# A change to a kernel

A Trainium2 kernel in raw Bass. Each change is traced through the code before it is run; then its result is given, and at the end why.

## The inputs

From the reference program:

~~~python
kernel_name = 'mk_gnn_resnorm_d1_gnn_r32_19520d'
_drawn_inputs = setup_inputs
def setup_inputs(seed: int=0):
    np.random.seed(seed)
    _w = jnp.asarray
    def _rec_inputs():
        import jax
        import jax.numpy as jnp
        _gk = jax.random.key(seed)
        x = -0.0008691 + 1 * jax.random.normal(jax.random.fold_in(_gk, 1), (3125, 64), jnp.float32)
        _s = jax.random.randint(jax.random.fold_in(_gk, 2), (25000,), 0, 3125, jnp.int32)
        _d = jax.random.randint(jax.random.fold_in(_gk, 3), (25000,), 0, 3125, jnp.int32)
        _loop = jnp.arange(3125, dtype=jnp.int32)
        src = jnp.concatenate([_s, _d, _loop])
        dst = jnp.concatenate([_d, _s, _loop])
        _o = jnp.argsort(dst, stable=True)
        src = src[_o]
        dst = dst[_o]
        edge_attr_8 = -0.000153872 + 1.00011 * jax.random.normal(jax.random.fold_in(_gk, 12), (53125, 8), jnp.float32)
        return (x, src, dst, edge_attr_8)
    x, src, dst, edge_attr_8 = _rec_inputs()
    def _L0_gnn_setup():
        import jax, jax.numpy as jnp
        import numpy as np
        N_NODES = 625
        N_EDGES = 31250
        C = 64
        H = 64
        N_BASIS = 8
        key = jax.random.key(seed)
        ks = jax.random.split(key, 10)
        def glorot(k, shape):
            fan_in, fan_out = (shape[0], shape[1])
            lim = np.sqrt(6.0 / (fan_in + fan_out)).astype(np.float32)
            return jax.random.uniform(k, shape, jnp.float32, -lim, lim)
        return {'p': jax.random.normal(ks[0], (N_NODES, C), jnp.float32), 'idx_i': jax.random.randint(ks[1], (N_EDGES,), 0, N_NODES), 'idx_j': jax.random.randint(ks[2], (N_EDGES,), 0, N_NODES), 'basis': jax.random.normal(ks[3], (N_EDGES, N_BASIS), jnp.float32), 'pp_W': glorot(ks[4], (C, C)), 'pp_b': jnp.zeros((C,), jnp.float32), 'pi_W1': glorot(ks[5], (2 * C, H)), 'pi_b1': jnp.zeros((H,), jnp.float32), 'pi_W2': glorot(ks[6], (H, H * N_BASIS)), 'ii_W': glorot(ks[7], (H, C)), 'ii_b': jnp.zeros((C,), jnp.float32)}
    _L0_gnn_all = _L0_gnn_setup()
    _L0_gnn_in = {k: v for k, v in _L0_gnn_all.items() if k in ('pp_W', 'pp_b', 'pi_W1', 'pi_b1', 'pi_W2', 'ii_W', 'ii_b')}
    del _L0_gnn_all
    return {'x': x, 'src': src, 'dst': dst, 'edge_attr_8': edge_attr_8, 'L0_gnn_pp_W': _L0_gnn_in['pp_W'], 'L0_gnn_pp_b': _L0_gnn_in['pp_b'], 'L0_gnn_pi_W1': _L0_gnn_in['pi_W1'], 'L0_gnn_pi_b1': _L0_gnn_in['pi_b1'], 'L0_gnn_pi_W2': _L0_gnn_in['pi_W2'], 'L0_gnn_ii_W': _L0_gnn_in['ii_W'], 'L0_gnn_ii_b': _L0_gnn_in['ii_b']}
def setup_inputs(seed=0):
    import zlib
    import numpy as np
    out = dict(_drawn_inputs(seed))
    spreads = {'L0_gnn_pp_b': (0.0, 0.1), 'L0_gnn_pi_b1': (0.0, 0.1), 'L0_gnn_ii_b': (0.0, 0.1)}
    factors = {}
    for name, (base, spread) in spreads.items():
        noise = np.random.default_rng([zlib.crc32(name.encode()), seed]).standard_normal(out[name].shape)
        drawn = base * np.exp(spread * noise) if base else spread * noise
        out[name] = jnp.asarray(drawn.astype(out[name].dtype))
    for name, factor in factors.items():
        out[name] = (out[name] * factor).astype(out[name].dtype)
    return out
~~~

## The kernel

This version passes the check below.

~~~python
import concourse.bass as bass
from concourse import mybir
from contextlib import ExitStack
F32 = mybir.dt.float32
F16 = mybir.dt.float16
BF16 = mybir.dt.bfloat16
I32 = mybir.dt.int32
U32 = mybir.dt.uint32
ALU = mybir.AluOpType
ACT = mybir.ActivationFunctionType
AX = mybir.AxisListType
def gnn_residual_norm_kernel(nc, x, src, dst, basis, pp_w, pp_b, pi_w1, pi_b1, pi_w2, ii_w, ii_b, out):
    P = 128
    N, C = x.shape
    E = src.shape[0]
    NB = basis.shape[1]
    H = ii_w.shape[0]
    EPP = E // P
    TAIL = E - P * EPP
    TG = 4
    TA = 3
    TILES = EPP + 1
    GROUPS = TILES // TG
    assert TILES % (2 * TG) == 0 and TAIL <= P and C == H == 64
    HALF = (N + 1) // 2 + 1
    REST = N - HALF
    SB_COLS = HALF // 4
    assert HALF % 4 == 0 and SB_COLS <= 512
    BLK = -(-HALF // P)
    FULL = HALF // BLK
    HTAIL = (HALF - FULL * BLK, REST - FULL * BLK)
    USED = FULL + 1
    assert all(0 < n < BLK for n in HTAIL) and 96 <= FULL < P
    TABLE_CHUNKS = ((0, 6), (6, BLK))
    assert max(HTAIL) <= 6
    CHUNKS = [(lo, min(lo + 4, BLK)) for lo in range(0, BLK, 4)]
    a_table = nc.dram_tensor("a_table", (N, H), F32, kind="Internal").ap()
    b_table = nc.dram_tensor("b_table", (N, H), F32, kind="Internal").ap()
    ctx = ExitStack()
    with ctx:
        def sb(name, shape, dt=F32):
            return ctx.enter_context(nc.sbuf_tensor(name, shape, dt))
        def sem(name):
            return ctx.enter_context(nc.semaphore(name))
        bank = [ctx.enter_context(nc.psum_tensor(f"bank{i}", [P, 512], F32)) for i in range(8)]
        sums_ps = bank[0:4]
        hv_ps = bank[4:6]
        turn_ps = bank[6:8]
        index = sb("index", [P, 2, TILES], I32)
        basis_sb = sb("basis_sb", [P, TILES, NB])
        x_sb = sb("x_sb", [P, 2, BLK, C])
        w_diag = sb("w_diag", [P, 2, C])
        w1_diag = sb("w1_diag", [P, 2, 2, H])
        b1_row = sb("b1_row", [P, 2, 2, H])
        ppb_col = sb("ppb_col", [P, 1])
        w2_sb = sb("w2_sb", [H, H * NB])
        iib_row = sb("iib_row", [P, C])
        iiw_sb = sb("iiw_sb", [H, C])
        ident = sb("ident", [P, P])
        node_i = sb("node_i", [P, HALF], I32)
        node_row = sb("node_row", [P, HALF], F16)
        x_pairs = sb("x_pairs", [P, BLK, 2, C])
        x_turned = sb("x_turned", [P, BLK * P])
        p1_turned = sb("p1_turned", [P, BLK * P])
        ab_sb = sb("ab_sb", [P, 2, 2, BLK, H])
        ident16 = sb("ident16", [P, P], F16)
        w2_turned = sb("w2_turned", [H, NB, 2, H])
        v_f = sb("v_f", [P, NB * C])
        v_parts = sb("v_parts", [P, 2, NB * C], F16)
        zeros = sb("zeros", [P, 512], BF16)
        src_f = sb("src_f", [P, TILES])
        upper = sb("upper", [P, TILES])
        place = sb("place", [P, TILES, 3], I32)
        stage = sb("stage", [P, 2, 2, TG], I32)
        rows = sb("rows", [P, 2, 2, TG, H])
        basis_g = sb("basis_g", [P, 2, TG, NB])
        place_g = sb("place_g", [P, 2, TG, 3], I32)
        h_sb = sb("h_sb", [P, 2, TG, H])
        h_parts = sb("h_parts", [P, 2, TG, 2, H], F16)
        h_turned = sb("h_turned", [P, 2, TG, P], F16)
        prod = sb("prod", [P, 2, TG, NB + 1, C])
        z_sb = sb("z_sb", [P, 2, TG, C])
        msg = sb("msg", [P, 2, TG, C])
        split = sb("split", [P, 2, TG, 2, C], F16)
        parts = sb("parts", [P, 2, TG, 2, 2, C], F16)
        onehot = sb("onehot", [P, 2, TG, HALF], F16)
        agg = sb("agg", [P, USED * BLK])
        y = sb("y", [P, 2, BLK, C])
        sq = sb("sq", [P, 2, BLK, C])
        x_sum = sb("x_sum", [P, 2, BLK])
        xc = sb("xc", [P, 2, BLK, C])
        centre = sb("centre", [P, P])
        mean_of = sb("mean_of", [P, P])
        var = sb("var", [P, 2, BLK])
        std = sb("std", [P, 2, BLK])
        rstd = sb("rstd", [P, 2, BLK])
        eps = sb("eps", [P, 1])
        root_eps = sb("root_eps", [P, 1])
        s_index = sem("s_index")
        s_basis = sem("s_basis")
        s_iib = sem("s_iib")
        s_x = sem("s_x")
        s_w = sem("s_w")
        s_w1 = sem("s_w1")
        s_w2 = sem("s_w2")
        s_pre = sem("s_pre")
        s_xclear = sem("s_xclear")
        s_wclear = sem("s_wclear")
        s_ident = sem("s_ident")
        s_iota = sem("s_iota")
        s_dve = sem("s_dve")
        s_pairs = sem("s_pairs")
        s_xt = sem("s_xt")
        s_xc = sem("s_xc")
        s_p1 = sem("s_p1")
        s_th = sem("s_th")
        s_ab = sem("s_ab")
        s_abc = sem("s_abc")
        s_w2t = sem("s_w2t")
        s_w2c = sem("s_w2c")
        s_v = sem("s_v")
        s_vc = sem("s_vc")
        s_tables = sem("s_tables")
        staged = sem("staged")
        pool_turns = sem("pool_turns")
        gathered = [sem("gathered0"), sem("gathered1")]
        h_added = sem("h_added")
        h_high = sem("h_high")
        h_ready = sem("h_ready")
        h_transposed = sem("h_transposed")
        h_copied = sem("h_copied")
        hv_ready = sem("hv_ready")
        act_products = sem("act_products")
        dve_products = sem("dve_products")
        z_ready = sem("z_ready")
        activated = sem("activated")
        placed = sem("placed")
        rest_ready = sem("rest_ready")
        parts_ready = sem("parts_ready")
        onehot_ready = sem("onehot_ready")
        scattered = sem("scattered")
        sums_done = sem("sums_done")
        agg_ready = sem("agg_ready")
        agg_turned = sem("agg_turned")
        y_ready = sem("y_ready")
        s_centre = sem("s_centre")
        squared = sem("squared")
        y_var = sem("y_var")
        y_std = sem("y_std")
        y_rstd = sem("y_rstd")
        normed = sem("normed")
        stored = sem("stored")
        block = ctx.enter_context(nc.Block())
        def by_partition(t):
            return [t[h * HALF:h * HALF + FULL * BLK, :].rearrange("(p j) c -> p j c", j=BLK) for h in range(2)]
        def last_nodes(t, h):
            lo = h * HALF + FULL * BLK
            return t[lo:lo + HTAIL[h], :].rearrange("(o j) c -> o j c", o=1)
        def write_table(eng, table, i):
            for lo, hi in TABLE_CHUNKS:
                eng.wait_ge(s_abc, (hi + 1) // 2)
                for h, whole in enumerate(by_partition(table)):
                    eng.dma_start(whole[:, lo:hi, :], ab_sb[0:FULL, i, h, lo:hi, :]).then_inc(s_tables, 16)
                    if lo == 0:
                        eng.dma_start(last_nodes(table, h), ab_sb[FULL:USED, i, h, 0:HTAIL[h], :]).then_inc(s_tables, 16)
        N_TABLES = 16 * 2 * 2 * (len(TABLE_CHUNKS) + 1)
        @block.sync
        def _(sp):
            for h, whole in enumerate(by_partition(x)):
                sp.dma_start(x_sb[0:96, h, :, :], whole[0:96, :, :]).then_inc(s_x, 16)
            sp.wait_ge(s_xclear, 1)
            for h, whole in enumerate(by_partition(x)):
                sp.dma_start(x_sb[96:FULL, h, :, :], whole[96:FULL, :, :]).then_inc(s_x, 16)
                sp.dma_start(x_sb[FULL:USED, h, 0:HTAIL[h], :], last_nodes(x, h)).then_inc(s_x, 16)
            sp.wait_ge(s_pre, 1)
            for i, v in enumerate((src, dst)):
                sp.dma_start(index[:, i, 0:EPP], v[0:P * EPP].rearrange("(p t) -> p t", t=EPP)).then_inc(s_index, 16)
                sp.dma_start(index[0:TAIL, i, EPP:TILES], v[P * EPP:E].rearrange("(p t) -> p t", t=1)).then_inc(s_index, 16)
            write_table(sp, a_table, 0)
            sp.dma_start(basis_sb[:, 0:EPP, :], basis[0:P * EPP, :].rearrange("(p t) b -> p t b", t=EPP)).then_inc(s_basis, 16)
            sp.dma_start(basis_sb[0:TAIL, EPP, :], basis[P * EPP:E, :]).then_inc(s_basis, 16)
            for q, (lo, hi) in enumerate(CHUNKS):
                sp.wait_ge(normed, q + 1)
                for h, whole in enumerate(by_partition(out)):
                    sp.dma_start(whole[:, lo:hi, :], y[0:FULL, h, lo:hi, :]).then_inc(stored, 16)
                    if lo == 0:
                        sp.dma_start(last_nodes(out, h), y[FULL:USED, h, 0:HTAIL[h], :]).then_inc(stored, 16)
            sp.wait_ge(stored, 16 * (2 * len(CHUNKS) + 2))
        @block.gpsimd
        def _(pool):
            pool.memset(w_diag[:, :, :], 0.0)
            pool.memset(w1_diag[:, :, :, :], 0.0)
            pool.memset(b1_row[:, :, :, :], 0.0).then_inc(s_wclear, 1)
            pool.memset(ident[:, :], 0.0).then_inc(s_ident, 1)
            pool.wait_ge(s_ident, 1)
            pool.affine_select(out=ident[:, :], in_=ident[:, :], compare_op=ALU.not_equal, fill=1.0,
                               base=0, pattern=[[-1, P]], channel_multiplier=1).then_inc(s_ident, 1)
            pool.iota(node_i[:, :], pattern=[[1, HALF]], base=0, channel_multiplier=0).then_inc(s_iota, 1)
            def gather(g, slot, first):
                pool.wait_ge(staged, g + 1)
                if not first:
                    pool.wait_ge(h_added, g - 1)
                pool.sem_inc(pool_turns, 1)
                for t in range(TG):
                    for i, table in enumerate((a_table, b_table)):
                        pool.indirect_dma_start(
                            rows[:, slot, i, t, :], None, table[:, :],
                            bass.IndirectOffsetOnAxis(stage[:, slot, i, t:t + 1].bitcast(U32), 0)
                        ).then_inc(gathered[slot], 16)
            pool.wait_ge(s_tables, N_TABLES)
            gather(0, 0, True)
            gather(1, 1, True)
            with pool.Fori(1, GROUPS // 2) as i:
                gather(2 * i, 0, False)
                gather(2 * i + 1, 1, False)
        @block.vector
        def _(dve):
            v = nc.vector
            step = [0]
            def chain(inst):
                step[0] += 1
                inst.then_inc(s_dve, 1)
                dve.wait_ge(s_dve, step[0])
            v.memset(x_sb[96:P, :, :, :], 0.0).then_inc(s_xclear, 1)
            v.memset(index[:, :, EPP:TILES], 0)
            v.memset(basis_sb[:, EPP, :], 0.0).then_inc(s_pre, 1)
            v.memset(place[:, EPP:TILES, :], 0)
            v.memset(zeros[:, :], 0.0)
            v.memset(eps[:, :], 1e-5)
            v.memset(agg[:, HALF:USED * BLK], 0.0)
            dve.wait_ge(s_x, 16 * 6)
            for lo, hi in CHUNKS:
                v.tensor_copy(x_pairs[:, lo:hi, :, :].rearrange("p j h c -> p h j c"), x_sb[:, :, lo:hi, :]).then_inc(s_pairs, 1)
            dve.wait_ge(s_ident, 2)
            v.tensor_copy(ident16[:, :], ident[:, :])
            def stage_index(g, slot):
                v.tensor_copy(stage[:, slot, :, :], index[:, :, bass.ds(TG * g, TG)]).then_inc(staged, 1)
            dve.wait_ge(s_index, 16 * 4)
            stage_index(0, 0)
            stage_index(1, 1)
            for b in range(4):
                dve.wait_ge(s_xt, b + 1)
                n = min(512, BLK * P - 512 * b)
                v.tensor_copy(x_turned[:, 512 * b:512 * b + n], bank[b][:, 0:n]).then_inc(s_xc, 1)
            dve.wait_ge(s_w1, 16 * 3)
            for q in range((BLK + 1) // 2):
                dve.wait_ge(s_ab, q + 1)
                k = min(2, BLK - 2 * q)
                v.tensor_tensor(ab_sb[:, :, :, 2 * q:2 * q + k, :].rearrange("p a h j c -> p (a h) j c"),
                                bank[q][:, 0:k * 256].rearrange("p (j n c) -> p n j c", n=4, c=H),
                                b1_row[:, :, :, :].rearrange("p a h c -> p (a h) c").unsqueeze(2).to_broadcast([P, 4, k, H]),
                                ALU.add).then_inc(s_abc, 1)
            dve.wait_ge(s_w2t, 1)
            v.tensor_copy(w2_turned[:, :, :, :],
                          bank[4][0:H, :].rearrange("j (b k) -> j b k", k=H).unsqueeze(2).to_broadcast([H, NB, 2, H])
                          ).then_inc(s_w2c, 1)
            dve.wait_ge(s_v, 1)
            chain(v.tensor_copy(v_f[:, :], bank[5][:, :]))
            chain(v.tensor_copy(v_parts[:, 0, :], v_f[:, :]))
            v.tensor_tensor(v_parts[:, 1, :], v_f[:, :], v_parts[:, 0, :], ALU.subtract).then_inc(s_vc, 1)
            dve.wait_ge(s_iota, 1)
            v.tensor_copy(node_row[:, :], node_i[:, :])
            chain(v.tensor_copy(src_f[:, :], index[:, 0, :]))
            chain(v.tensor_scalar(upper[:, :], src_f[:, :], float(HALF), None, ALU.is_ge))
            for rows_of, cols in ((slice(0, P), slice(0, EPP)), (slice(0, TAIL), slice(EPP, TILES))):
                v.scalar_tensor_tensor(out=place[rows_of, cols, 0].bitcast(F32), in0=upper[rows_of, cols], scalar=-float(HALF),
                                       in1=src_f[rows_of, cols], op0=ALU.mult, op1=ALU.add)
                v.tensor_scalar(place[rows_of, cols, 1], upper[rows_of, cols], -1.0, None, ALU.add)
                last = v.tensor_scalar(place[rows_of, cols, 2], upper[rows_of, cols], -1.0, None, ALU.mult)
            chain(last)
            chain(v.memset(mean_of[:, :], 0.0))
            for h in range(2):
                last = v.memset(mean_of[64 * h:64 * h + 64, C * h:C * h + C], 1.0 / C)
            chain(last)
            v.tensor_tensor(centre[:, :], ident[:, :], mean_of[:, :], ALU.subtract).then_inc(s_centre, 1)
            chain(v.tensor_reduce(x_sum[:, :, :], x_sb[:, :, :, :], axis=AX.X, op=ALU.add))
            chain(v.scalar_tensor_tensor(out=xc[:, :, :, :].rearrange("p h j c -> p (h j) c"),
                                         in0=x_sum[:, :, :].rearrange("p h j -> p (h j)").unsqueeze(2).to_broadcast([P, 2 * BLK, C]),
                                         scalar=-1.0 / C, in1=x_sb[:, :, :, :].rearrange("p h j c -> p (h j) c"),
                                         op0=ALU.mult, op1=ALU.add))
            chain(v.tensor_scalar(xc[:, :, :, :], xc[:, :, :, :], 2.0, None, ALU.mult))
            dve.wait_ge(s_basis, 16 * 2)
            dve.wait_ge(s_iib, 16)
            chain(v.tensor_copy(prod[:, :, :, NB, :].rearrange("p s t c -> p (s t) c"),
                                iib_row[:, :].unsqueeze(1).to_broadcast([P, 2 * TG, C])))
            def take_h(g, pair, slot, stage_next):
                dve.wait_ge(gathered[slot], 2 * TG * 16 * (pair + 1))
                if stage_next:
                    stage_index(g + 2, slot)
                v.tensor_tensor(h_sb[:, slot, :, :], rows[:, slot, 0, :, :], rows[:, slot, 1, :, :],
                                ALU.add).then_inc(h_added, 1)
                v.tensor_copy(basis_g[:, slot, :, :], basis_sb[:, bass.ds(TG * g, TG), :])
                dve.wait_ge(h_added, g + 1)
                v.tensor_copy(h_parts[:, slot, :, 0, :], h_sb[:, slot, :, :]).then_inc(h_high, 1)
                dve.wait_ge(h_high, g + 1)
                v.tensor_tensor(h_parts[:, slot, :, 1, :], h_sb[:, slot, :, :], h_parts[:, slot, :, 0, :],
                                ALU.subtract).then_inc(h_ready, 1)
            def sum_products(g, slot):
                if TA < TG:
                    dve.wait_ge(hv_ready, TG * (g + 1))
                for t in range(TA, TG):
                    v.tensor_tensor(prod[:, slot, t, 0:NB, :], hv_ps[t % 2][:, :].rearrange("p (b c) -> p b c", c=C),
                                    basis_g[:, slot, t, :].unsqueeze(2).to_broadcast([P, NB, C]),
                                    ALU.mult).then_inc(dve_products, 1)
                dve.wait_ge(act_products, TA * (g + 1))
                if TA < TG:
                    dve.wait_ge(dve_products, g + 1)
                v.tensor_reduce(z_sb[:, slot, :, :], prod[:, slot, :, :, :].rearrange("p t b c -> p t c b"),
                                axis=AX.X, op=ALU.add).then_inc(z_ready, 1)
            def scatter_operands(g, slot, first):
                v.tensor_copy(place_g[:, slot, :, :], place[:, bass.ds(TG * g, TG), :]).then_inc(placed, 1)
                dve.wait_ge(placed, g + 1)
                if not first:
                    dve.wait_ge(scattered, TG * (g - 1))
                for t in range(TG):
                    v.tensor_scalar(onehot[:, slot, t, :], node_row[:, :], place_g[:, slot, t, 0:1].bitcast(F32), None,
                                    ALU.is_equal).then_inc(onehot_ready, 1)
                dve.wait_ge(activated, g + 1)
                v.tensor_tensor(split[:, slot, :, 1, :], msg[:, slot, :, :], split[:, slot, :, 0, :],
                                ALU.subtract).then_inc(rest_ready, 1)
                dve.wait_ge(rest_ready, g + 1)
                for part in range(2):
                    last = v.tensor_tensor(parts[:, slot, :, part, :, :].bitcast(I32),
                                           split[:, slot, :, part, :].bitcast(I32).unsqueeze(2).to_broadcast([P, TG, 2, C // 2]),
                                           place_g[:, slot, :, 1:3].unsqueeze(3).to_broadcast([P, TG, 2, C // 2]),
                                           ALU.bitwise_and)
                last.then_inc(parts_ready, 1)
            take_h(0, 0, 0, True)
            for g in (1, 2, 3):
                take_h(g, g // 2, g % 2, True)
                sum_products(g - 1, 1 - g % 2)
                scatter_operands(g - 1, 1 - g % 2, g < 3)
            with dve.Fori(2, GROUPS // 2 - 1) as i:
                for slot in range(2):
                    take_h(2 * i + slot, i, slot, True)
                    sum_products(2 * i + slot - 1, 1 - slot)
                    scatter_operands(2 * i + slot - 1, 1 - slot, False)
            for g in (GROUPS - 2, GROUPS - 1):
                take_h(g, g // 2, g % 2, False)
                sum_products(g - 1, 1 - g % 2)
                scatter_operands(g - 1, 1 - g % 2, False)
            sum_products(GROUPS - 1, 1)
            scatter_operands(GROUPS - 1, 1, False)
            for b in (0, 2):
                dve.wait_ge(sums_done, b + 1)
                v.tensor_copy(agg[:, b * SB_COLS:(b + 1) * SB_COLS], sums_ps[b][:, 0:SB_COLS]).then_inc(agg_ready, 1)
            for q, (lo, hi) in enumerate(CHUNKS):
                dve.wait_ge(agg_turned, q + 1)
                v.tensor_tensor(y[0:USED, :, lo:hi, :], xc[0:USED, :, lo:hi, :],
                                bank[4 + q][0:USED, 0:(hi - lo) * P].rearrange("p (j h c) -> p h j c", h=2, c=C),
                                ALU.add).then_inc(y_ready, 1)
            for q, (lo, hi) in enumerate(CHUNKS):
                dve.wait_ge(squared, q + 1)
                v.tensor_reduce(var[0:USED, :, lo:hi], sq[0:USED, :, lo:hi, :], axis=AX.X, op=ALU.add).then_inc(y_var, 1)
            for q, (lo, hi) in enumerate(CHUNKS):
                dve.wait_ge(y_std, q + 1)
                v.reciprocal(rstd[0:USED, :, lo:hi], std[0:USED, :, lo:hi]).then_inc(y_rstd, 1)
                dve.wait_ge(y_rstd, q + 1)
                v.tensor_tensor(y[0:USED, :, lo:hi, :], y[0:USED, :, lo:hi, :],
                                rstd[0:USED, :, lo:hi].unsqueeze(3).to_broadcast([USED, 2, hi - lo, C]),
                                ALU.mult).then_inc(normed, 1)
        @block.scalar
        def _(act):
            a = nc.scalar
            act.wait_ge(s_wclear, 1)
            for h in range(2):
                part = slice(64 * h, 64 * h + 64)
                act.dma_start(w_diag[part, h, :], pp_w[:, :]).then_inc(s_w, 16)
                act.dma_start(ppb_col[part, :], pp_b.rearrange("(p o) -> p o", o=1)).then_inc(s_w, 16)
            for h in range(2):
                act.dma_start(w1_diag[64 * h:64 * h + 64, :, h, :], pi_w1.rearrange("(a k) c -> k a c", a=2)).then_inc(s_w1, 16)
            act.dma_start(b1_row[:, 0, :, :], pi_b1.rearrange("(o h c) -> o h c", o=1, h=1).to_broadcast([P, 2, H])).then_inc(s_w1, 16)
            act.wait_ge(s_w, 16 * 4)
            for b in range(4):
                act.wait_ge(s_p1, b + 1)
                n = min(512, BLK * P - 512 * b)
                a.activation(p1_turned[:, 512 * b:512 * b + n], bank[4 + b][:, 0:n], ACT.Tanh,
                             bias=ppb_col[:, 0:1]).then_inc(s_th, 1)
            act.dma_start(iiw_sb[:, :], ii_w[:, :]).then_inc(s_w2, 16)
            act.dma_start(w2_sb[:, :], pi_w2[:, :]).then_inc(s_w2, 16)
            write_table(act, b_table, 1)
            act.dma_start(iib_row[:, :], ii_b.rearrange("(o c) -> o c", o=1).to_broadcast([P, C])).then_inc(s_iib, 16)
            def copy_h(g, slot):
                act.wait_ge(h_transposed, g + 1)
                a.activation(h_turned[:, slot, :, :], turn_ps[slot][:, 0:TG * P // 2].bitcast(F16).rearrange("p (t e) -> p t e", e=P),
                             ACT.Copy).then_inc(h_copied, 1)
            def products(g, slot, t):
                act.wait_ge(hv_ready, TG * g + t + 1)
                for b in range(NB):
                    last = a.activation(prod[:, slot, t, b, :], hv_ps[t % 2][:, b * C:(b + 1) * C], ACT.Copy,
                                        scale=basis_g[:, slot, t, b:b + 1])
                last.then_inc(act_products, 1)
            def messages(g, slot, first):
                act.wait_ge(z_ready, g + 1)
                if not first:
                    act.wait_ge(parts_ready, g - 1)
                a.activation(msg[:, slot, :, :], z_sb[:, slot, :, :], ACT.Tanh)
                a.activation(split[:, slot, :, 0, :], z_sb[:, slot, :, :], ACT.Tanh).then_inc(activated, 1)
            def group(g, slot, first_messages, back=True):
                copy_h(g, slot)
                for t in range(TA):
                    products(g, slot, t)
                    if t == 0 and back:
                        messages(g - 1, 1 - slot, first_messages)
            group(0, 0, True, back=False)
            for g in (1, 2, 3):
                group(g, g % 2, g < 3)
            with act.Fori(2, GROUPS // 2) as i:
                for slot in range(2):
                    group(2 * i + slot, slot, False)
            messages(GROUPS - 1, 1, False)
            a.activation(root_eps[:, :], eps[:, :], ACT.Sqrt)
            for b in (1, 3):
                act.wait_ge(sums_done, b + 1)
                a.activation(agg[:, b * SB_COLS:(b + 1) * SB_COLS], sums_ps[b][:, 0:SB_COLS], ACT.Copy).then_inc(agg_ready, 1)
            for q, (lo, hi) in enumerate(CHUNKS):
                act.wait_ge(y_ready, q + 1)
                a.activation(sq[0:USED, :, lo:hi, :], y[0:USED, :, lo:hi, :], ACT.Square).then_inc(squared, 1)
            for q, (lo, hi) in enumerate(CHUNKS):
                act.wait_ge(y_var, q + 1)
                a.activation(std[0:USED, :, lo:hi], var[0:USED, :, lo:hi], ACT.Sqrt, bias=eps[0:USED, 0:1],
                             scale=1.0 / C).then_inc(y_std, 1)
        @block.tensor
        def _(pe):
            m = nc.tensor
            pe.wait_ge(s_ident, 2)
            for j in range(BLK):
                if j % 4 == 0:
                    pe.wait_ge(s_pairs, j // 4 + 1)
                last = m.transpose(bank[j // 4][:, (j % 4) * P:(j % 4 + 1) * P],
                                   x_pairs[:, j, :, :].rearrange("p h c -> p (h c)"), ident[:, :])
                if j % 4 == 3 or j == BLK - 1:
                    last.then_inc(s_xt, 1)
            pe.wait_ge(s_w, 16 * 4)
            for b in range(4):
                pe.wait_ge(s_xc, b + 1)
                n = min(512, BLK * P - 512 * b)
                m.matmul(bank[4 + b][:, 0:n], w_diag[:, :, :].rearrange("p h c -> p (h c)"),
                         x_turned[:, 512 * b:512 * b + n], start=True, stop=True).then_inc(s_p1, 1)
            pe.wait_ge(s_w1, 16 * 3)
            for j in range(BLK):
                pe.wait_ge(s_th, j // 4 + 1)
                last = m.matmul(bank[j // 2][:, (j % 2) * 256:(j % 2 + 1) * 256], p1_turned[:, j * P:(j + 1) * P],
                                w1_diag[:, :, :, :].rearrange("p a h c -> p (a h c)"), start=True, stop=True)
                if j % 2 == 1 or j == BLK - 1:
                    last.then_inc(s_ab, 1)
            pe.wait_ge(s_w2, 16 * 2)
            pe.wait_ge(s_abc, (BLK + 1) // 2)
            w2_b = w2_sb[:, :].rearrange("k (j b) -> k b j", b=NB)
            for b in range(NB):
                last = m.transpose(bank[4][0:H, b * H:(b + 1) * H], w2_b[:, b, :], ident[0:H, 0:H])
            last.then_inc(s_w2t, 1)
            pe.wait_ge(s_w2c, 1)
            for b in range(NB):
                last = m.matmul(bank[5][:, b * C:(b + 1) * C], w2_turned[:, b, :, :].rearrange("j d k -> j (d k)"),
                                iiw_sb[:, :], start=True, stop=True)
            last.then_inc(s_v, 1)
            for b in range(4):
                m.matmul(sums_ps[b][:, 0:SB_COLS], zeros[:, 0:P], zeros[:, 0:SB_COLS], start=True, stop=False,
                         skip_group_check=True)
            pe.wait_ge(s_vc, 1)
            def transpose_h(g, slot):
                pe.wait_ge(h_ready, g + 1)
                for t in range(TG):
                    last = m.transpose(turn_ps[slot][:, t * P // 2:(t + 1) * P // 2].bitcast(F16),
                                       h_parts[:, slot, t, :, :].rearrange("p a k -> p (a k)"), ident16[:, :])
                last.then_inc(h_transposed, 1)
            def times_v(g, slot, t, first):
                if t == 0:
                    pe.wait_ge(h_copied, g + 1)
                if TA == TG:
                    if not (first and t < 2):
                        pe.wait_ge(act_products, TG * g + t - 1)
                elif t >= 2:
                    pe.wait_ge(act_products, TA * g + t - 1)
                elif not first and t == 0:
                    pe.wait_ge(act_products, TA * g)
                elif not first:
                    pe.wait_ge(dve_products, g)
                for part in range(2):
                    last = m.matmul(hv_ps[t % 2][:, :], h_turned[:, slot, t, :], v_parts[:, part, :],
                                    start=(part == 0), stop=(part == 1))
                last.then_inc(hv_ready, 1)
            def scatter_tile(g, slot, t, close=False):
                if t == 0:
                    pe.wait_ge(parts_ready, g + 1)
                pe.wait_ge(onehot_ready, TG * g + t + 1)
                for part, b in [(p, b) for b in range(4) for p in range(2)] if close else [(p, b) for p in range(2) for b in range(4)]:
                    last = m.matmul(sums_ps[b][:, 0:SB_COLS],
                                    parts[:, slot, t, part, :, :].rearrange("p h c -> p (h c)"),
                                    onehot[:, slot, t, b * SB_COLS:(b + 1) * SB_COLS],
                                    start=False, stop=close and part == 1, skip_group_check=True)
                    if close and part == 1:
                        last.then_inc(sums_done, 1)
                if not close:
                    last.then_inc(scattered, 1)
            def group(g, slot, first=False, back=True):
                transpose_h(g, slot)
                for t in range(TG):
                    if back and t != 1:
                        scatter_tile(g - 2, slot, max(t - 1, 0))
                    times_v(g, slot, t, first)
                if back:
                    scatter_tile(g - 2, slot, TG - 1)
            for g in range(4):
                group(g, g % 2, first=g == 0, back=g >= 2)
            with pe.Fori(2, GROUPS // 2) as i:
                for slot in range(2):
                    group(2 * i + slot, slot)
            for g in range(GROUPS - 2, GROUPS):
                for t in range(TG):
                    scatter_tile(g, g % 2, t, close=(g, t) == (GROUPS - 1, TG - 1))
            pe.wait_ge(agg_ready, 4)
            pe.wait_ge(z_ready, GROUPS)
            pe.wait_ge(s_centre, 1)
            agg_by_block = agg[:, :].rearrange("p (n j) -> p j n", j=BLK)
            for j in range(BLK):
                last = m.matmul(bank[4 + j // 4][0:USED, (j % 4) * P:(j % 4 + 1) * P], agg_by_block[:, j, :],
                                centre[:, :], start=True, stop=True)
                if j % 4 == 3 or j == BLK - 1:
                    last.then_inc(agg_turned, 1)
_INS = ['x', 'src', 'dst', 'edge_attr_8', 'L0_gnn_pp_W', 'L0_gnn_pp_b', 'L0_gnn_pi_W1', 'L0_gnn_pi_b1',
        'L0_gnn_pi_W2', 'L0_gnn_ii_W', 'L0_gnn_ii_b']
def kernel(**inputs):
    import numpy as _np
    import concourse.bacc as _bacc
    from concourse import mybir as _mybir
    from concourse.bass_utils import run_bass_kernel_spmd as _run
    nc = _bacc.Bacc("TRN2", target_bir_lowering=False, num_devices=1)
    arrays, args = {}, []
    for name in _INS:
        a = _np.ascontiguousarray(inputs[name])
        arrays[f"in_{name}_dram"] = a
        args.append(nc.dram_tensor(f"in_{name}_dram", a.shape, _mybir.dt.from_np(a.dtype), kind="ExternalInput").ap())
    shape = inputs['x'].shape
    args.append(nc.dram_tensor("out_0_dram", tuple(shape), _mybir.dt.float32, kind="ExternalOutput").ap())
    gnn_residual_norm_kernel(nc, *args)
    r = _run(nc, [arrays], core_ids=[0])
    return r.results[0]["out_0_dram"]
~~~

## The check

Each version is built for the chip and then run in the instruction-level simulator with its race detector on. The run must end, and the outputs must be finite and agree with the reference within bounds. A version can fail by a data race, a semaphore race, a deadlock, NaN or inf, wrong values, a read of memory that it has not written, or a refusal by the build. The simulator fills memory that was never written with NaN and refuses most reads of bytes that still belong to an earlier tile.

## Change 1, to the kernel above

~~~diff
--- before.py
+++ after.py
@@ -31,8 +31,9 @@
     HTAIL = (HALF - FULL * BLK, REST - FULL * BLK)
     USED = FULL + 1
     assert all(0 < n < BLK for n in HTAIL) and 96 <= FULL < P
-    TABLE_CHUNKS = ((0, 6), (6, BLK))
-    assert max(HTAIL) <= 6
+    TABLE_CHUNKS = ((0, 8), (8, BLK))
+    assert max(HTAIL) <= 8 and REST // BLK == FULL
+    SPRAY = FULL // 16 * 16
     CHUNKS = [(lo, min(lo + 4, BLK)) for lo in range(0, BLK, 4)]
     a_table = nc.dram_tensor("a_table", (N, H), F32, kind="Internal").ap()
     b_table = nc.dram_tensor("b_table", (N, H), F32, kind="Internal").ap()
@@ -51,7 +52,7 @@
         x_sb = sb("x_sb", [P, 2, BLK, C])
         w_diag = sb("w_diag", [P, 2, C])
         w1_diag = sb("w1_diag", [P, 2, 2, H])
-        b1_row = sb("b1_row", [P, 2, 2, H])
+        b1_row = sb("b1_row", [P, 2, H])
         ppb_col = sb("ppb_col", [P, 1])
         w2_sb = sb("w2_sb", [H, H * NB])
         iib_row = sb("iib_row", [P, C])
@@ -60,8 +61,8 @@
         node_i = sb("node_i", [P, HALF], I32)
         node_row = sb("node_row", [P, HALF], F16)
         x_pairs = sb("x_pairs", [P, BLK, 2, C])
-        x_turned = sb("x_turned", [P, BLK * P])
-        p1_turned = sb("p1_turned", [P, BLK * P])
+        x_turned = sb("x_turned", [P, BLK * USED])
+        p1_turned = sb("p1_turned", [P, BLK * USED])
         ab_sb = sb("ab_sb", [P, 2, 2, BLK, H])
         ident16 = sb("ident16", [P, P], F16)
         w2_turned = sb("w2_turned", [H, NB, 2, H])
@@ -104,7 +105,6 @@
         s_w1 = sem("s_w1")
         s_w2 = sem("s_w2")
         s_pre = sem("s_pre")
-        s_xclear = sem("s_xclear")
         s_wclear = sem("s_wclear")
         s_ident = sem("s_ident")
         s_iota = sem("s_iota")
@@ -114,13 +114,15 @@
         s_xc = sem("s_xc")
         s_p1 = sem("s_p1")
         s_th = sem("s_th")
-        s_ab = sem("s_ab")
-        s_abc = sem("s_abc")
+        s_a_ps = sem("s_a_ps")
+        s_b_ps = sem("s_b_ps")
+        s_a = sem("s_a")
+        s_b = sem("s_b")
         s_w2t = sem("s_w2t")
         s_w2c = sem("s_w2c")
         s_v = sem("s_v")
         s_vc = sem("s_vc")
-        s_tables = sem("s_tables")
+        s_tables = [sem("s_a_table"), sem("s_b_table")]
         staged = sem("staged")
         pool_turns = sem("pool_turns")
         gathered = [sem("gathered0"), sem("gathered1")]
@@ -156,27 +158,26 @@
         def last_nodes(t, h):
             lo = h * HALF + FULL * BLK
             return t[lo:lo + HTAIL[h], :].rearrange("(o j) c -> o j c", o=1)
-        def write_table(eng, table, i):
+        first_x = x[0:USED * BLK, :].rearrange("(p j) c -> p j c", j=BLK)
+        second_x = by_partition(x)[1]
+        def write_table(eng, table, i, h, ready):
             for lo, hi in TABLE_CHUNKS:
-                eng.wait_ge(s_abc, (hi + 1) // 2)
-                for h, whole in enumerate(by_partition(table)):
-                    eng.dma_start(whole[:, lo:hi, :], ab_sb[0:FULL, i, h, lo:hi, :]).then_inc(s_tables, 16)
-                    if lo == 0:
-                        eng.dma_start(last_nodes(table, h), ab_sb[FULL:USED, i, h, 0:HTAIL[h], :]).then_inc(s_tables, 16)
-        N_TABLES = 16 * 2 * 2 * (len(TABLE_CHUNKS) + 1)
+                eng.wait_ge(ready, (hi + 3) // 4)
+                eng.dma_start(by_partition(table)[h][:, lo:hi, :], ab_sb[0:FULL, i, h, lo:hi, :]).then_inc(s_tables[i], 16)
+                if lo == 0:
+                    eng.dma_start(last_nodes(table, h), ab_sb[FULL:USED, i, h, 0:HTAIL[h], :]).then_inc(s_tables[i], 16)
+        N_TABLE = 16 * 2 * (len(TABLE_CHUNKS) + 1)
         @block.sync
         def _(sp):
-            for h, whole in enumerate(by_partition(x)):
-                sp.dma_start(x_sb[0:96, h, :, :], whole[0:96, :, :]).then_inc(s_x, 16)
-            sp.wait_ge(s_xclear, 1)
-            for h, whole in enumerate(by_partition(x)):
-                sp.dma_start(x_sb[96:FULL, h, :, :], whole[96:FULL, :, :]).then_inc(s_x, 16)
-                sp.dma_start(x_sb[FULL:USED, h, 0:HTAIL[h], :], last_nodes(x, h)).then_inc(s_x, 16)
+            sp.dma_start(x_sb[0:SPRAY, 0, :, :], first_x[0:SPRAY, :, :]).then_inc(s_x, 16)
+            sp.dma_start(x_sb[0:SPRAY, 1, :, :], second_x[0:SPRAY, :, :]).then_inc(s_x, 16)
+            sp.dma_start(x_sb[SPRAY:USED, 0, :, :], first_x[SPRAY:USED, :, :]).then_inc(s_x, 16)
             sp.wait_ge(s_pre, 1)
             for i, v in enumerate((src, dst)):
                 sp.dma_start(index[:, i, 0:EPP], v[0:P * EPP].rearrange("(p t) -> p t", t=EPP)).then_inc(s_index, 16)
                 sp.dma_start(index[0:TAIL, i, EPP:TILES], v[P * EPP:E].rearrange("(p t) -> p t", t=1)).then_inc(s_index, 16)
-            write_table(sp, a_table, 0)
+            write_table(sp, a_table, 0, 0, s_a)
+            write_table(sp, b_table, 1, 0, s_b)
             sp.dma_start(basis_sb[:, 0:EPP, :], basis[0:P * EPP, :].rearrange("(p t) b -> p t b", t=EPP)).then_inc(s_basis, 16)
             sp.dma_start(basis_sb[0:TAIL, EPP, :], basis[P * EPP:E, :]).then_inc(s_basis, 16)
             for q, (lo, hi) in enumerate(CHUNKS):
@@ -189,30 +190,33 @@
         @block.gpsimd
         def _(pool):
             pool.memset(w_diag[:, :, :], 0.0)
-            pool.memset(w1_diag[:, :, :, :], 0.0)
-            pool.memset(b1_row[:, :, :, :], 0.0).then_inc(s_wclear, 1)
+            pool.memset(w1_diag[:, :, :, :], 0.0).then_inc(s_wclear, 1)
             pool.memset(ident[:, :], 0.0).then_inc(s_ident, 1)
             pool.wait_ge(s_ident, 1)
             pool.affine_select(out=ident[:, :], in_=ident[:, :], compare_op=ALU.not_equal, fill=1.0,
                                base=0, pattern=[[-1, P]], channel_multiplier=1).then_inc(s_ident, 1)
             pool.iota(node_i[:, :], pattern=[[1, HALF]], base=0, channel_multiplier=0).then_inc(s_iota, 1)
-            def gather(g, slot, first):
+            def fetch(slot, i):
+                for t in range(TG):
+                    pool.indirect_dma_start(
+                        rows[:, slot, i, t, :], None, (a_table, b_table)[i][:, :],
+                        bass.IndirectOffsetOnAxis(stage[:, slot, i, t:t + 1].bitcast(U32), 0)
+                    ).then_inc(gathered[slot], 16)
+            def gather(g, slot):
                 pool.wait_ge(staged, g + 1)
-                if not first:
-                    pool.wait_ge(h_added, g - 1)
+                pool.wait_ge(h_added, g - 1)
                 pool.sem_inc(pool_turns, 1)
-                for t in range(TG):
-                    for i, table in enumerate((a_table, b_table)):
-                        pool.indirect_dma_start(
-                            rows[:, slot, i, t, :], None, table[:, :],
-                            bass.IndirectOffsetOnAxis(stage[:, slot, i, t:t + 1].bitcast(U32), 0)
-                        ).then_inc(gathered[slot], 16)
-            pool.wait_ge(s_tables, N_TABLES)
-            gather(0, 0, True)
-            gather(1, 1, True)
+                fetch(slot, 0)
+                fetch(slot, 1)
+            for i in range(2):
+                pool.wait_ge(s_tables[i], N_TABLE)
+                for g in range(2):
+                    if i == 0:
+                        pool.wait_ge(staged, g + 1)
+                    fetch(g, i)
             with pool.Fori(1, GROUPS // 2) as i:
-                gather(2 * i, 0, False)
-                gather(2 * i + 1, 1, False)
+                gather(2 * i, 0)
+                gather(2 * i + 1, 1)
         @block.vector
         def _(dve):
             v = nc.vector
@@ -221,7 +225,6 @@
                 step[0] += 1
                 inst.then_inc(s_dve, 1)
                 dve.wait_ge(s_dve, step[0])
-            v.memset(x_sb[96:P, :, :, :], 0.0).then_inc(s_xclear, 1)
             v.memset(index[:, :, EPP:TILES], 0)
             v.memset(basis_sb[:, EPP, :], 0.0).then_inc(s_pre, 1)
             v.memset(place[:, EPP:TILES, :], 0)
@@ -230,7 +233,7 @@
             v.memset(agg[:, HALF:USED * BLK], 0.0)
             dve.wait_ge(s_x, 16 * 6)
             for lo, hi in CHUNKS:
-                v.tensor_copy(x_pairs[:, lo:hi, :, :].rearrange("p j h c -> p h j c"), x_sb[:, :, lo:hi, :]).then_inc(s_pairs, 1)
+                v.tensor_copy(x_pairs[0:USED, lo:hi, :, :].rearrange("p j h c -> p h j c"), x_sb[0:USED, :, lo:hi, :]).then_inc(s_pairs, 1)
             dve.wait_ge(s_ident, 2)
             v.tensor_copy(ident16[:, :], ident[:, :])
             def stage_index(g, slot):
@@ -238,18 +241,15 @@
             dve.wait_ge(s_index, 16 * 4)
             stage_index(0, 0)
             stage_index(1, 1)
-            for b in range(4):
+            for b, (lo, hi) in enumerate(CHUNKS):
                 dve.wait_ge(s_xt, b + 1)
-                n = min(512, BLK * P - 512 * b)
-                v.tensor_copy(x_turned[:, 512 * b:512 * b + n], bank[b][:, 0:n]).then_inc(s_xc, 1)
+                v.tensor_copy(x_turned[:, lo * USED:hi * USED], bank[b][:, 0:(hi - lo) * USED]).then_inc(s_xc, 1)
             dve.wait_ge(s_w1, 16 * 3)
-            for q in range((BLK + 1) // 2):
-                dve.wait_ge(s_ab, q + 1)
-                k = min(2, BLK - 2 * q)
-                v.tensor_tensor(ab_sb[:, :, :, 2 * q:2 * q + k, :].rearrange("p a h j c -> p (a h) j c"),
-                                bank[q][:, 0:k * 256].rearrange("p (j n c) -> p n j c", n=4, c=H),
-                                b1_row[:, :, :, :].rearrange("p a h c -> p (a h) c").unsqueeze(2).to_broadcast([P, 4, k, H]),
-                                ALU.add).then_inc(s_abc, 1)
+            for q, (lo, hi) in enumerate(CHUNKS):
+                dve.wait_ge(s_a_ps, q + 1)
+                v.tensor_tensor(ab_sb[0:USED, 0, :, lo:hi, :],
+                                bank[q][0:USED, 0:(hi - lo) * P].rearrange("p (j h c) -> p h j c", h=2, c=H),
+                                b1_row[0:USED, :, :].unsqueeze(2).to_broadcast([USED, 2, hi - lo, H]), ALU.add).then_inc(s_a, 1)
             dve.wait_ge(s_w2t, 1)
             v.tensor_copy(w2_turned[:, :, :, :],
                           bank[4][0:H, :].rearrange("j (b k) -> j b k", k=H).unsqueeze(2).to_broadcast([H, NB, 2, H])
@@ -273,12 +273,12 @@
                 last = v.memset(mean_of[64 * h:64 * h + 64, C * h:C * h + C], 1.0 / C)
             chain(last)
             v.tensor_tensor(centre[:, :], ident[:, :], mean_of[:, :], ALU.subtract).then_inc(s_centre, 1)
-            chain(v.tensor_reduce(x_sum[:, :, :], x_sb[:, :, :, :], axis=AX.X, op=ALU.add))
-            chain(v.scalar_tensor_tensor(out=xc[:, :, :, :].rearrange("p h j c -> p (h j) c"),
-                                         in0=x_sum[:, :, :].rearrange("p h j -> p (h j)").unsqueeze(2).to_broadcast([P, 2 * BLK, C]),
-                                         scalar=-1.0 / C, in1=x_sb[:, :, :, :].rearrange("p h j c -> p (h j) c"),
+            chain(v.tensor_reduce(x_sum[0:USED, :, :], x_sb[0:USED, :, :, :], axis=AX.X, op=ALU.add))
+            chain(v.scalar_tensor_tensor(out=xc[0:USED, :, :, :].rearrange("p h j c -> p (h j) c"),
+                                         in0=x_sum[0:USED, :, :].rearrange("p h j -> p (h j)").unsqueeze(2).to_broadcast([USED, 2 * BLK, C]),
+                                         scalar=-1.0 / C, in1=x_sb[0:USED, :, :, :].rearrange("p h j c -> p (h j) c"),
                                          op0=ALU.mult, op1=ALU.add))
-            chain(v.tensor_scalar(xc[:, :, :, :], xc[:, :, :, :], 2.0, None, ALU.mult))
+            chain(v.tensor_scalar(xc[0:USED, :, :, :], xc[0:USED, :, :, :], 2.0, None, ALU.mult))
             dve.wait_ge(s_basis, 16 * 2)
             dve.wait_ge(s_iib, 16)
             chain(v.tensor_copy(prod[:, :, :, NB, :].rearrange("p s t c -> p (s t) c"),
@@ -307,7 +307,7 @@
                     dve.wait_ge(dve_products, g + 1)
                 v.tensor_reduce(z_sb[:, slot, :, :], prod[:, slot, :, :, :].rearrange("p t b c -> p t c b"),
                                 axis=AX.X, op=ALU.add).then_inc(z_ready, 1)
-            def scatter_operands(g, slot, first):
+            def one_hots(g, slot, first):
                 v.tensor_copy(place_g[:, slot, :, :], place[:, bass.ds(TG * g, TG), :]).then_inc(placed, 1)
                 dve.wait_ge(placed, g + 1)
                 if not first:
@@ -315,6 +315,7 @@
                 for t in range(TG):
                     v.tensor_scalar(onehot[:, slot, t, :], node_row[:, :], place_g[:, slot, t, 0:1].bitcast(F32), None,
                                     ALU.is_equal).then_inc(onehot_ready, 1)
+            def message_parts(g, slot):
                 dve.wait_ge(activated, g + 1)
                 v.tensor_tensor(split[:, slot, :, 1, :], msg[:, slot, :, :], split[:, slot, :, 0, :],
                                 ALU.subtract).then_inc(rest_ready, 1)
@@ -325,6 +326,9 @@
                                            place_g[:, slot, :, 1:3].unsqueeze(3).to_broadcast([P, TG, 2, C // 2]),
                                            ALU.bitwise_and)
                 last.then_inc(parts_ready, 1)
+            def scatter_operands(g, slot, first):
+                one_hots(g, slot, first)
+                message_parts(g, slot)
             take_h(0, 0, 0, True)
             for g in (1, 2, 3):
                 take_h(g, g // 2, g % 2, True)
@@ -335,12 +339,16 @@
                     take_h(2 * i + slot, i, slot, True)
                     sum_products(2 * i + slot - 1, 1 - slot)
                     scatter_operands(2 * i + slot - 1, 1 - slot, False)
-            for g in (GROUPS - 2, GROUPS - 1):
-                take_h(g, g // 2, g % 2, False)
-                sum_products(g - 1, 1 - g % 2)
-                scatter_operands(g - 1, 1 - g % 2, False)
+            take_h(GROUPS - 2, GROUPS // 2 - 1, 0, False)
+            sum_products(GROUPS - 3, 1)
+            scatter_operands(GROUPS - 3, 1, False)
+            one_hots(GROUPS - 2, 0, False)
+            take_h(GROUPS - 1, GROUPS // 2 - 1, 1, False)
+            sum_products(GROUPS - 2, 0)
+            message_parts(GROUPS - 2, 0)
+            one_hots(GROUPS - 1, 1, False)
             sum_products(GROUPS - 1, 1)
-            scatter_operands(GROUPS - 1, 1, False)
+            message_parts(GROUPS - 1, 1)
             for b in (0, 2):
                 dve.wait_ge(sums_done, b + 1)
                 v.tensor_copy(agg[:, b * SB_COLS:(b + 1) * SB_COLS], sums_ps[b][:, 0:SB_COLS]).then_inc(agg_ready, 1)
@@ -362,6 +370,9 @@
         @block.scalar
         def _(act):
             a = nc.scalar
+            act.dma_start(x_sb[SPRAY:FULL, 1, :, :], second_x[SPRAY:FULL, :, :]).then_inc(s_x, 16)
+            act.dma_start(x_sb[FULL:USED, 1, 0:HTAIL[1], :], last_nodes(x, 1)).then_inc(s_x, 16)
+            act.dma_start(x_sb[FULL:USED, 1, HTAIL[1]:BLK, :], x[0:BLK - HTAIL[1], :].rearrange("(o j) c -> o j c", o=1)).then_inc(s_x, 16)
             act.wait_ge(s_wclear, 1)
             for h in range(2):
                 part = slice(64 * h, 64 * h + 64)
@@ -369,16 +380,20 @@
                 act.dma_start(ppb_col[part, :], pp_b.rearrange("(p o) -> p o", o=1)).then_inc(s_w, 16)
             for h in range(2):
                 act.dma_start(w1_diag[64 * h:64 * h + 64, :, h, :], pi_w1.rearrange("(a k) c -> k a c", a=2)).then_inc(s_w1, 16)
-            act.dma_start(b1_row[:, 0, :, :], pi_b1.rearrange("(o h c) -> o h c", o=1, h=1).to_broadcast([P, 2, H])).then_inc(s_w1, 16)
+            act.dma_start(b1_row[:, :, :], pi_b1.rearrange("(o h c) -> o h c", o=1, h=1).to_broadcast([P, 2, H])).then_inc(s_w1, 16)
             act.wait_ge(s_w, 16 * 4)
-            for b in range(4):
+            for b, (lo, hi) in enumerate(CHUNKS):
                 act.wait_ge(s_p1, b + 1)
-                n = min(512, BLK * P - 512 * b)
-                a.activation(p1_turned[:, 512 * b:512 * b + n], bank[4 + b][:, 0:n], ACT.Tanh,
+                a.activation(p1_turned[:, lo * USED:hi * USED], bank[4 + b][:, 0:(hi - lo) * USED], ACT.Tanh,
                              bias=ppb_col[:, 0:1]).then_inc(s_th, 1)
             act.dma_start(iiw_sb[:, :], ii_w[:, :]).then_inc(s_w2, 16)
             act.dma_start(w2_sb[:, :], pi_w2[:, :]).then_inc(s_w2, 16)
-            write_table(act, b_table, 1)
+            write_table(act, a_table, 0, 1, s_a)
+            for q, (lo, hi) in enumerate(CHUNKS):
+                act.wait_ge(s_b_ps, q + 1)
+                a.activation(ab_sb[0:USED, 1, :, lo:hi, :], bank[4 + q][0:USED, 0:(hi - lo) * P].rearrange("p (j h c) -> p h j c", h=2, c=H),
+                             ACT.Copy).then_inc(s_b, 1)
+            write_table(act, b_table, 1, 1, s_b)
             act.dma_start(iib_row[:, :], ii_b.rearrange("(o c) -> o c", o=1).to_broadcast([P, C])).then_inc(s_iib, 16)
             def copy_h(g, slot):
                 act.wait_ge(h_transposed, g + 1)
@@ -427,25 +442,27 @@
             for j in range(BLK):
                 if j % 4 == 0:
                     pe.wait_ge(s_pairs, j // 4 + 1)
-                last = m.transpose(bank[j // 4][:, (j % 4) * P:(j % 4 + 1) * P],
-                                   x_pairs[:, j, :, :].rearrange("p h c -> p (h c)"), ident[:, :])
+                last = m.transpose(bank[j // 4][:, (j % 4) * USED:(j % 4 + 1) * USED],
+                                   x_pairs[0:USED, j, :, :].rearrange("p h c -> p (h c)"), ident[0:USED, 0:USED])
                 if j % 4 == 3 or j == BLK - 1:
                     last.then_inc(s_xt, 1)
             pe.wait_ge(s_w, 16 * 4)
-            for b in range(4):
+            for b, (lo, hi) in enumerate(CHUNKS):
                 pe.wait_ge(s_xc, b + 1)
-                n = min(512, BLK * P - 512 * b)
-                m.matmul(bank[4 + b][:, 0:n], w_diag[:, :, :].rearrange("p h c -> p (h c)"),
-                         x_turned[:, 512 * b:512 * b + n], start=True, stop=True).then_inc(s_p1, 1)
+                m.matmul(bank[4 + b][:, 0:(hi - lo) * USED], w_diag[:, :, :].rearrange("p h c -> p (h c)"),
+                         x_turned[:, lo * USED:hi * USED], start=True, stop=True).then_inc(s_p1, 1)
             pe.wait_ge(s_w1, 16 * 3)
-            for j in range(BLK):
-                pe.wait_ge(s_th, j // 4 + 1)
-                last = m.matmul(bank[j // 2][:, (j % 2) * 256:(j % 2 + 1) * 256], p1_turned[:, j * P:(j + 1) * P],
-                                w1_diag[:, :, :, :].rearrange("p a h c -> p (a h c)"), start=True, stop=True)
-                if j % 2 == 1 or j == BLK - 1:
-                    last.then_inc(s_ab, 1)
+            for i, ready in enumerate((s_a_ps, s_b_ps)):
+                for j in range(BLK):
+                    pe.wait_ge(s_th, j // 4 + 1 if i == 0 else len(CHUNKS))
+                    last = m.matmul(bank[4 * i + j // 4][0:USED, (j % 4) * P:(j % 4 + 1) * P],
+                                    p1_turned[:, j * USED:(j + 1) * USED],
+                                    w1_diag[:, i, :, :].rearrange("p h c -> p (h c)"), start=True, stop=True)
+                    if j % 4 == 3 or j == BLK - 1:
+                        last.then_inc(ready, 1)
             pe.wait_ge(s_w2, 16 * 2)
-            pe.wait_ge(s_abc, (BLK + 1) // 2)
+            pe.wait_ge(s_a, len(CHUNKS))
+            pe.wait_ge(s_b, len(CHUNKS))
             w2_b = w2_sb[:, :].rearrange("k (j b) -> k b j", b=NB)
             for b in range(NB):
                 last = m.transpose(bank[4][0:H, b * H:(b + 1) * H], w2_b[:, b, :], ident[0:H, 0:H])
~~~

### Trace

1. Hunks in diff order.
 - Constants: `TABLE_CHUNKS`, new `SPRAY`.
 - Buffers: `b1_row` loses an axis; `x_turned` and `p1_turned` use a 121-column pitch.
 - Semaphores: `s_xclear`, `s_ab`, `s_abc` and the single `s_tables` go; `s_a_ps`, `s_b_ps`, `s_a`, `s_b` and two table semaphores come.
 - `write_table`: one half per call, counting per table.
 - sync: three x loads; halves 0 of both tables.
 - gpsimd: `b1_row` memset gone; first two gathers split by table.
 - vector: x memset gone; `0:USED` ranges; bias add for table a only; `scatter_operands` split and the tail reordered.
 - scalar: three x loads; ACT copies table b; halves 1 of both tables.
 - tensor: 121-wide transposes; A matmuls in banks 0-3, B matmuls in banks 4-7.

2. Constants. N=3125 and E=53125 give EPP=415, TAIL=5, TILES=416, GROUPS=104. HALF=1564, REST=1561, BLK=13, FULL=120, HTAIL=(4,1), USED=121, SPRAY=112. CHUNKS are (0,4),(4,8),(8,12),(12,13). `max(HTAIL) <= 8` and 1561//13=120 both hold, so the asserts pass.

3. Does every byte of `x_sb[0:121]` get written now that the memset is gone? `first_x` is x rows 0..1572, inside 3125. Half 0 gets partitions 0-111 and 112-120 with all 13 blocks. Half 1 gets 0-111 from sync and 112-119 from scalar. On partition 120, block 0 comes from `last_nodes(x, 1)` (row 3124), and `x_sb[FULL:USED, 1, HTAIL[1]:BLK, :]` takes rows 0..11 into blocks 1..12. Coverage is complete and disjoint. The surplus is finite filler. It cannot reach the output, because `last_nodes` stores only HTAIL blocks. Six loads bring `s_x` to 96, exactly the `16 * 6` waited for.

4. Does anything still read partitions 121-127 of `x_sb`, `x_pairs`, `xc` or `ab_sb`? The copies, `x_sum`, both `xc` operations and the transposes are cut to `0:USED`; `y` already read `xc[0:USED]`. Table DMAs read `ab_sb[0:FULL]` and `[FULL:USED]`. No reader is left.

5. Transposes. The input is [121,128], identity [121,121], output [128,121] at column (j%4)*121, at most 484 of 512 fp32 columns. A bank never overflows. fp32 addresses stay multiples of four bytes. Among transposes, the skill's PSUM page restricts odd counts only for those of 1- or 2-byte elements, so 121 fp32 columns land where addressed. DVE copies 484 columns (121 for the last chunk) to `x_turned[:, lo*121:hi*121]`, and the slices of `p1_turned` at j*121 match that pitch. The layout is consistent.

6. PSUM reuse. A matmuls write banks 0-3 after PE has waited `s_xc` up to 4, so DVE has left those banks. B matmuls write banks 4-7 after `s_th` reaches `len(CHUNKS)` = 4, so every Tanh read is finished. DVE reads bank q after `s_a_ps >= q+1`; that increment sits on bank q's last matmul (j=3, 7, 11, 12). ACT does the same in bank 4+q with `s_b_ps`. Before the w2 transposes into bank 4, PE waits `s_a >= 4` and `s_b >= 4`; this also covers the zeroing of banks 0-3 and the first uses of 5, 6 and 7. Under the skill's bank × quadrant rule, no two engines are left in one bank.

7. Operands. Each A matmul has K=128, M=121, N=128. DVE's add takes one PSUM input [121,2,k,64] and one SBUF broadcast of the same shape. `b1_row` is wholly written by its DMA, counted in `s_w1` and waited for. Table b formerly added zero, so the ACT copy gives the same value. ACT may read PSUM. `s_wclear` now sits on the w1 memset, after the `w_diag` one. Each Q7 core starts the second only after its own share of the first, and completion needs all eight, so both clears precede the DMAs.

8. Table writes. `(hi + 3) // 4` is 2 for hi=8 and 4 for hi=13, matching blocks 0-7 and 0-12. Each table has two halves of three DMAs, 96 increments; `N_TABLE` = 16*2*3 = 96. Sync and scalar share each semaphore, but the waits ask for the full total. Rows 0-1559, 1560-1563, 1564-3123 and 3124 cover each table.

9. Start-up cycles? ACT waits on `s_a` before copying B. `s_a` needs DVE and the A matmuls, which need Tanh results and the `s_w1` loads, both already issued. PE proceeds to B without ACT's B copies, and `s_w2` loads are issued before ACT blocks. Sync waits on `s_b` before loading basis; DVE wants basis only after `s_vc` work, whose inputs do not need basis. No cycle.

10. Gathers. Pool waits table a, then `staged` 1 and 2, fetching four rows sets per slot; then table b, four more per slot. `gathered[0]` reaches 8*16=128, as `take_h(0)` requires. Could group 2 add to it early? `gather(2, 0)` waits `staged >= 3`, which DVE raises only after seeing 128, and `h_added >= 1`. So no count is ambiguous and `rows` slots are not overwritten early. A middle trip, g=50, waits `staged >= 51` and `h_added >= 49`, which is group 48 consumed. The missing early `pool_turns` increments matter to no wait, since none names it.

11. DVE tail: can `one_hots(102)` hang before `take_h(103)`? It waits `scattered >= 404`, groups 0..100. PE finishes group 100's scatter inside its group 102. That needs `h_ready >= 103`, `dve_products >= 102` and parts of group 100, all already done by DVE. Its last `times_v` needs `act_products >= 308`, after ACT's `messages(101)`, which needs `z_ready >= 102`: raised by `sum_products(101)`. It proceeds.

12. `one_hots(103)` waits `scattered >= 408`. PE group 103 needs `h_ready >= 104`, `dve_products >= 103`, and `act_products` up to 311; ACT needs `z_ready >= 103` for `messages(102)`. `take_h(103)` and `sum_products(102)` come earlier in DVE order. `message_parts(102)` waits `activated >= 103`, produced by that same message call, which asks only `parts_ready >= 101`. No hang.

13. Tail data. Does `place_g[0]` still hold group 102 at `message_parts(102)`? Between them only slot 1 calls intervene, and `one_hots(103)` writes slot 1 afterwards. `parts` slot 0 is free because 404 was awaited, slot 1 because of 408. `placed` and `onehot_ready` still rise in group order, and `parts_ready` ends at 104. This closes.

14. Weighing. No fault was found. The riskiest new access is the read of `x_sb` partition 120, half 1, no longer cleared by a memset; the filler DMA from `x[0:BLK - HTAIL[1], :]` under `s_x >= 96` closes it. Next is the bank 4-7 reuse for B, closed by `s_th >= 4` and `s_b >= 4`. The remaining doubt is a builder rule about the new shapes. The forecast is a pass.

Verdict before the run: it passes the check (chance of passing: 87 in 100).

### Result

The version passed the check.

## Why change 1 passed

A near version read memory that it had not written, or went out of bounds:

~~~text
RuntimeError: Attempt to read data for sbuf tensor x_sb (id: 8) accessed memory that's partially uninitialized
~~~

From that version to this one (the hunks that bear on the fault; 5 others are left out):

~~~diff
--- before.py
+++ after.py
@@ -234,5 +234,5 @@
             dve.wait_ge(s_x, 16 * 6)
             for lo, hi in CHUNKS:
-                v.tensor_copy(x_pairs[:, lo:hi, :, :].rearrange("p j h c -> p h j c"), x_sb[:, :, lo:hi, :]).then_inc(s_pairs, 1)
+                v.tensor_copy(x_pairs[0:USED, lo:hi, :, :].rearrange("p j h c -> p h j c"), x_sb[0:USED, :, lo:hi, :]).then_inc(s_pairs, 1)
             dve.wait_ge(s_ident, 2)
             v.tensor_copy(ident16[:, :], ident[:, :])
@@ -275,10 +274,10 @@
             chain(last)
             v.tensor_tensor(centre[:, :], ident[:, :], mean_of[:, :], ALU.subtract).then_inc(s_centre, 1)
-            chain(v.tensor_reduce(x_sum[:, :, :], x_sb[:, :, :, :], axis=AX.X, op=ALU.add))
-            chain(v.scalar_tensor_tensor(out=xc[:, :, :, :].rearrange("p h j c -> p (h j) c"),
-                                         in0=x_sum[:, :, :].rearrange("p h j -> p (h j)").unsqueeze(2).to_broadcast([P, 2 * BLK, C]),
-                                         scalar=-1.0 / C, in1=x_sb[:, :, :, :].rearrange("p h j c -> p (h j) c"),
+            chain(v.tensor_reduce(x_sum[0:USED, :, :], x_sb[0:USED, :, :, :], axis=AX.X, op=ALU.add))
+            chain(v.scalar_tensor_tensor(out=xc[0:USED, :, :, :].rearrange("p h j c -> p (h j) c"),
+                                         in0=x_sum[0:USED, :, :].rearrange("p h j -> p (h j)").unsqueeze(2).to_broadcast([USED, 2 * BLK, C]),
+                                         scalar=-1.0 / C, in1=x_sb[0:USED, :, :, :].rearrange("p h j c -> p (h j) c"),
                                          op0=ALU.mult, op1=ALU.add))
-            chain(v.tensor_scalar(xc[:, :, :, :], xc[:, :, :, :], 2.0, None, ALU.mult))
+            chain(v.tensor_scalar(xc[0:USED, :, :, :], xc[0:USED, :, :, :], 2.0, None, ALU.mult))
             dve.wait_ge(s_basis, 16 * 2)
             dve.wait_ge(s_iib, 16)
~~~

The removed `v.memset(x_sb[96:P, :, :, :], 0.0)` had supplied partitions 121 to 127 of `x_sb`, which no x load ever reached. With FULL=120 and USED=121, the new loads cover exactly `x_sb[0:USED]`. In half 1, partition 120 needs two of them: `last_nodes(x, 1)` fills block 0, and the load from `x[0:BLK - HTAIL[1], :]` fills blocks 1 to 12. All six are awaited by `dve.wait_ge(s_x, 16 * 6)`.

The version therefore holds only if every reader stops at USED. The `x_pairs` copy reads `x_sb[0:USED, :, lo:hi, :]`, and the `x_sum` and `xc` operations are cut the same way. The transposes then take `x_pairs[0:USED, j, :, :]` with `ident[0:USED, 0:USED]`.

The near version still read `x_sb[:, :, lo:hi, :]` and `x_sb[:, :, :, :]`. Its message names `x_sb` as partially uninitialized, which fits seven partitions without a writer. The message does not name the reading instruction; the first in DVE order is likely the `x_pairs` copy. The deciding rule comes from the check and the message: a DVE read, like those of `x_sb` here, must not touch bytes that were never written. In the kernel before the change, the memset protected the full-width reads.

On a chip. No chip run of this version is shown, and a pass in the simulator leaves that open.

The trace in hindsight. The forecast was right. Steps 3 and 4 decided it: the first proves that `0:USED` is fully written, the second that the x readers stop there.

One false step, 13: "only slot 1 calls intervene". `sum_products(GROUPS - 2, 0)` also stands between `one_hots(102)` and `message_parts(102)`, and it works on slot 0. It writes `prod` and `z_sb`, not `place_g`, so the conclusion stands.

The pass settles, for the simulator, the doubt left in step 14 about a builder rule on the 121-wide shapes.

To carry over. When a memset is removed because loads now cover a smaller partition range, check that the loads fill every byte of that range, odd last partition included, and that each reader of the tensor is narrowed to it.
